# A change to a kernel

A Trainium2 kernel in raw Bass. Each change is traced through the code before it is run; then its result is given, and at the end why.

## The inputs

From the reference program:

~~~python
kernel_name = 'mk_xattn_seq_d1_seqx_r2_9a43aa'
~~~

The reference program's inputs, by name, type and shape:

~~~text
x: float32 [8, 512, 1024]
ctx_2048: float32 [8, 512, 1024]
mask_Bx1xSxS2_ff0: float32 [8, 1, 512, 512]
L0_xattn_Wq: float32 [1024, 1024]
L0_xattn_bq: float32 [1024]
L0_xattn_Wk: float32 [1024, 256]
L0_xattn_bk: float32 [256]
L0_xattn_Wv: float32 [1024, 256]
L0_xattn_bv: float32 [256]
L0_xattn_Wo: float32 [1024, 1024]
L0_xattn_bo: float32 [1024]
L0_xattn_gamma: float32 [1024]
L0_xattn_beta: float32 [1024]
~~~

## The kernel

This version passes the check below. Parts that the changes do not touch are left out, as marked.

~~~python
from contextlib import ExitStack
import concourse.bass as bass
from concourse import mybir
F32 = mybir.dt.float32
F32R = mybir.dt.float32r
ALU = mybir.AluOpType
# ... lines 7 to 28 stand in the diff
        put(-0.5, "load_stack")
# ... lines 30 to 39 stand in the diff
        for j in range(2):
            put(1.3 + j, "v_turn", j)
            put(2.2 + j, "v_out", j)
        for st in (2, 3):
            put(6.6 + 2 * (st - 2), "mask_turn", st)
            put(7.6 + 2 * (st - 2), "mask_out", st)
    if g == 7 and more:
        put(-0.7, "load_mask")
        for st in (0, 1):
            put(14.6 + 4 * st, "mask_turn", st)
# ... lines 50 to 57 stand in the diff
            x = first + gap * d
# ... lines 59 to 76 stand in the diff
    if last and g == 5:
        put(3.5, "recip", 0)
    return [e for _, _, e in sorted(at, key=lambda x: (x[0], x[1]))]
def prologue():
    at = []
    for src in range(2):
        at += [("x_load", src, 0), ("x_load", src, 1)]
        for d in range(8):
            at.append(("x_turn", src, d))
            if d + 2 < 8:
                at.append(("x_load", src, d + 2))
            at += [("x_hi", src, d), ("x_lo", src, d)]
        if src == 0:
# ... lines 90 to 99 stand in the diff
                at += [("mask_turn", m - 5), ("mask_out", m - 5)]
            if m >= 7:
                at += [("p1", i) for i in range(4 * (m - 7), min(4 * (m - 6), 16))]
            if m == 10:
                at += [("shift_neg",), ("shift_turn",), ("shift_out",)]
    return at
def attention_kernel(nc, x, ctx, mask, wq, bq, wk, bk, wv, bv, wo, bo, gamma, beta, out):
    B, L, D = x.shape
    S = ctx.shape[1]
    KV = wk.shape[1]
    HD = 32
    NG = KV // HD
    GH = D // KV
    KD = D // P
    LT, ST = L // P, S // P
    SCALE = float(HD) ** -0.5
    EPS = 1e-6
    NB = B
    assert (L, S, GH * HD, NG, KD) == (512, 512, P, 8, 8)
    STEPS = [timeline(g, True, False) for g in range(NG)]
    LAST = [timeline(g, False, True) for g in range(NG)]
    FIRST = prologue()
# ... lines 122 to 133 left out
        for g, step in enumerate(steps):
# ... lines 135 to 146 left out
    def use0(t, key):
        return FIRST0.index(key) + 1 if isinstance(t, int) and t < 0 else 20 * (t + 1) + BODY0.index(key) + 1
# ... lines 149 to 153 left out
    with ExitStack() as stack:
        def sb(name, shape, dt, where=stack):
            return where.enter_context(nc.sbuf_tensor(name, shape, dt))
        def sem(name):
            return stack.enter_context(nc.semaphore(name))
        def dram(name, shape, dt):
            return nc.dram_tensor(name, shape, dt, kind="Internal").ap()
        q_hi_d = dram("q_hi_d", [NB * NG, P, L], F32)
        q_lo_d = dram("q_lo_d", [NB * NG, P, L], F32)
        k_hi_d = dram("k_hi_d", [NB * 2, P, S], F32)
        k_lo_d = dram("k_lo_d", [NB * 2, P, S], F32)
        o_d = dram("o_d", [NB * NG, P, L], F32)
        r_d = dram("r_d", [NB * NG, GH, L], F32)
        ri_d = dram("ri_d", [NB * NG, GH, L], F32)
        w_hi = sb("w_hi", [P, KD, D + 2 * KV], F32R)
        w_lo = sb("w_lo", [P, KD, D + 2 * KV], F32R)
        xT_hi = sb("xT_hi", [P, KD, L], F32R)
        xT_lo = sb("xT_lo", [P, KD, L], F32R)
        x_raw = sb("x_raw", [P, 2, L], F32)
        ident = sb("ident", [P, P], F32)
        ones = sb("ones", [P, HD], F32)
        bq_c = sb("bq_c", [P, NG], F32)
        bq_s = sb("bq_s", [P, NG], F32)
        bkv_c = sb("bkv_c", [P, 4], F32)
        eps_c = sb("eps_c", [P, 1], F32)
# ... lines 179 to 185 stand in the diff
                return sb(name, shape, dt, first_part)
            mask_l = sb1("mask_l", [P, LT, S], F32)
            mask_s = sb1("mask_s", [P, ST, L], F32)
            probs = sb1("probs", [P, 8, L], F32)
# ... lines 190 to 200 stand in the diff
        y_sb = sb("y_sb", [P, 2, D], F32)
        z_sb = sb("z_sb", [P, 2, D], F32)
        bo_b = sb("bo_b", [P, D], F32)
        gamma_b = sb("gamma_b", [P, D], F32)
        beta_b = sb("beta_b", [P, D], F32)
        stats = sb("stats", [P, 2, 6], F32)
        mean_var = sb("mean_var", [P, 2], F32)
        std = sb("std", [P, 1], F32)
        rstd = sb("rstd", [P, 1], F32)
        bank = [stack.enter_context(nc.psum_tensor(f"bank{i}", [P, 512], F32)) for i in range(8)]
        S1, S2, O_ps, R_ps, C = bank[0:2], bank[2:4], bank[4], bank[5], bank[6:8]
        Y = bank[0:4]
        consts_ready = sem("consts_ready")
        biases_in = sem("biases_in")
        bias_scaled = sem("bias_scaled")
        w_in = [sem(f"w_in{i}") for i in range(8)]
        w_hi_done, w_lo_done = sem("w_hi_done"), sem("w_lo_done")
# ... lines 218 to 225 stand in the diff
        p1_done, max_done = sem("p1_done"), sem("max_done")
        neg_hi, neg_lo = sem("neg_hi"), sem("neg_lo")
# ... lines 228 to 234 stand in the diff
        rows_in = sem("rows_in")
        o_in = [sem(f"o_in{i}") for i in range(4)]
        normed, on_hi, on_lo = sem("normed"), sem("on_hi"), sem("on_lo")
        res_in = [sem("res_in0"), sem("res_in1")]
        res_bo = sem("res_bo")
        y_full, y_added = sem("y_full"), sem("y_added")
# ... lines 241 to 257 stand in the diff
            for g in range(NG):
                for e in STEPS[g]:
                    do(0, g, e)
            with eng.Fori(1, NB - 1) as t:
                for g in range(NG):
                    for e in STEPS[g]:
                        do(t, g, e)
            for g in range(NG):
                for e in LAST[g]:
# ... lines 267 to 272 stand in the diff
            if d >= 2:
                return use_c(t, d % 2, ("x_turn", src, d - 2))
            if src == 1:
                return use_c(t, d % 2, ("x_turn", 0, d + 6))
            if isinstance(t, int) and t < 0:
                return 0
            return use_c(t - 1, d % 2, ("x_turn", 1, d + 6))
        def mask_use(t, st):
            if st < 2:
                return use1(t - 1, ("mask_turn", st))
            return use1(t, ("mask_turn", st))
        def w_place(n):
            return (n // 2, (n % 2) * 512) if n < 16 else (n - 16, D)
        def rows_of(a, part):
            cut = NG * (NB - 1)
            r = (a[0:cut] if part == 0 else a[cut:NG * NB]).rearrange("g h l -> (g h l)")
# ... lines 289 to 295 left out
        def _(sp):
# ... lines 297 to 302 left out
            for k, n in enumerate(order):
                if k >= 8:
                    sp.wait_ge(w_lo_done, k - 7)
                for cols, src in w_piece(n):
                    sp.dma_start(probs[:, k % 8, cols], src).then_inc(w_in[k % 8], 16)
                if k == 0:
                    with nc.allow_non_contiguous_dma(reason="bias columns, once"):
                        sp.dma_start(bq_c[:, :], bq.rearrange("(g p) -> p g", p=P)).then_inc(biases_in, 16)
                        sp.dma_start(bkv_c[:, 0:2], bk.rearrange("(g p) -> p g", p=P)).then_inc(biases_in, 16)
                        sp.dma_start(bkv_c[:, 2:4], bv.rearrange("(g p) -> p g", p=P)).then_inc(biases_in, 16)
            def do(t, g, e):
                kind = e[0]
                if kind == "x_load":
                    src, d = e[1], e[2]
                    before = use_of_turn(t, src, d)
                    wait(sp, c_full[d % 2], before)
                    dram_in = (ctx, x)[src][t + 1].rearrange("(a p) d -> p a d", p=P)[:, :, d * P:(d + 1) * P]
                    sp.dma_start(x_raw[:, d % 2, :].rearrange("p (a d) -> p a d", a=LT), dram_in)\
                      .then_inc(x_in[d % 2], 16)
                elif kind == "load_mask":
# ... lines 323 to 341 stand in the diff
                    k_hi, k_lo = (a[kr][k0:k0 + HD, :] for a in (k_hi_d, k_lo_d))
                    for i, (q, k) in enumerate(((q_hi, k_hi), (q_lo, k_hi), (q_hi, k_lo))):
                        sp.dma_start(k_stack[b][HD * i:HD * (i + 1), :].bitcast(F32), k).then_inc(stack_in, 16)
                        sp.dma_start(q_stack[b][HD * i:HD * (i + 1), :, :].bitcast(F32), q).then_inc(stack_in, 16)
                elif kind == "shift_out":
                    G = group(t, g) + 1
                    b = (g + 1) % 2
                    wait(sp, c_free[1], use1(t, ("shift_turn", g)))
# ... lines 350 to 357 stand in the diff
                        sp.wait_ge(wo_lo_done, n - 1)
# ... lines 359 to 375 stand in the diff
            sp.dma_start(beta_b[:, :], beta.rearrange("(a d) -> a d", a=1).broadcast_to([P, D])).then_inc(rows_in, 16)
            def load_o(b, g):
                n = NG * b + g
                wait(sp, on_lo, n - 3)
                sp.dma_start(o_raw[:, g % 4, :], o_d[n]).then_inc(o_in[g % 4], 16)
                for h in range(GH):
                    sp.dma_start(r_inv[HD * h:HD * (h + 1), g % 4, :],
                                 ri_d[n][h:h + 1, :].broadcast_to([HD, L])).then_inc(o_in[g % 4], 16)
            def load_res(b, lt):
                T = LT * b + lt
                wait(sp, y_added, 2 * (T - 1))
                sp.dma_start(x_res[:, lt % 2, :], x[b, lt * P:(lt + 1) * P, :]).then_inc(res_in[lt % 2], 16)
            def store(b, lt):
                T = LT * b + lt
                sp.wait_ge(z_done, T + 1)
                sp.dma_start(out[b, lt * P:(lt + 1) * P, :], z_sb[:, lt % 2, :]).then_inc(z_stored[lt % 2], 16)
            sp.wait_ge(ri_stored, 16)
            for g in range(NG):
                load_o(0, g)
                if g == 3:
                    load_res(0, 0)
                    load_res(0, 1)
# ... lines 398 to 417 stand in the diff
        def _(pool):
            nc.gpsimd.memset(ident[:, :], 0.0).then_inc(consts_ready, 1)
            nc.gpsimd.memset(ones[:, :], 1.0).then_inc(consts_ready, 1)
            nc.gpsimd.memset(eps_c[:, :], EPS).then_inc(consts_ready, 1)
            for i in range(2):
                pool.wait_ge(consts_ready, 3 + i)
                nc.gpsimd.memset(k_stack[i][96:98, :].bitcast(F32), 1.0).then_inc(consts_ready, 1)
# ... lines 425 to 430 stand in the diff
                nc.gpsimd.tensor_tensor(w_lo[:, k, c:c + 512], x_raw[:, n % 2, :],
                                        w_hi[:, k, c:c + 512].bitcast(F32), ALU.subtract).then_inc(wo_lo_done, 1)
            def lo(b, g, odd):
                n = NG * b + g
                _, d_lo = halves(odd)
                d_hi, _ = halves(odd)
                pool.wait_ge(on_hi, n + 1)
                nc.gpsimd.tensor_tensor(d_lo[:, g, :], o_raw[:, g % 4, :], d_hi[:, g, :].bitcast(F32),
                                        ALU.subtract).then_inc(on_lo, 1)
            def residual(b, lt):
                T = LT * b + lt
                pool.wait_ge(res_in[lt % 2], 16 * (2 * b + lt // 2 + 1))
                nc.gpsimd.tensor_tensor(x_res[:, lt % 2, :], x_res[:, lt % 2, :], bo_b[:, :], ALU.add)\
                  .then_inc(res_bo, 1)
# ... lines 445 to 447 left out
            def batch_rows(b, odd, more):
                for lt in range(LT):
                    residual(b, lt)
                    if more:
                        lo(b + 1, 2 * lt, 1 - odd)
                        lo(b + 1, 2 * lt + 1, 1 - odd)
            with pool.Fori(0, NB // 2 - 1) as p:
                batch_rows(2 * p, 0, True)
                batch_rows(2 * p + 1, 1, True)
            batch_rows(NB - 2, 0, True)
            batch_rows(NB - 1, 1, False)
        @block.scalar
        def _(act):
            order = list(range(16, 24)) + list(range(16))
            count = [0] * 8
            for k, n in enumerate(order):
                count[k % 8] += 32 if n >= 16 else 16
                act.wait_ge(w_in[k % 8], count[k % 8])
                d, c = w_place(n)
                nc.scalar.activation(w_hi[:, d, c:c + 512], probs[:, k % 8, :], ACT.Copy).then_inc(w_hi_done, 1)
            act.wait_ge(biases_in, 48)
            nc.scalar.mul(bq_s[:, :], bq_c[:, :], SCALE).then_inc(bias_scaled, 1)
            act.wait_ge(bias_scaled, 1)
            def do(t, g, e):
                kind = e[0]
# ... lines 473 to 497 stand in the diff
                    wait(act, pv_done, 4 * NG * t)
                    nc.scalar.activation(v_sb[:, :, j * P:(j + 1) * P],
                                         C[1][:, :].rearrange("p (s d) -> p s d", s=ST), ACT.Copy)\
                      .then_inc(c_free[1], 1)
                elif kind == "mask_out":
                    st = e[1]
                    act.wait_ge(c_full[1], use1(t, ("mask_turn", st)))
                    nt = t + 1 if g == 7 else t
                    wait(act, masked, 128 * nt - 16 + 4 * st + 4 if not (isinstance(nt, int) and nt == 0) else 0)
                    nc.scalar.activation(mask_s[:, st, :], C[1][:, :], ACT.Copy).then_inc(c_free[1], 1)
                elif kind == "shift_out":
                    G = group(t, g) + 1
                    act.wait_ge(c_full[1], use1(t, ("shift_turn", g)))
                    wait(act, shift_in, 32 * G)
                    nc.scalar.activation(shift_rows[:, :], C[1][0:32, 0:P], ACT.Copy).then_inc(c_free[1], 1)
                elif kind == "p2":
                    i = e[1]
# ... lines 515 to 536 stand in the diff
                act.wait_ge(normed, n + 1)
                wait(act, y_full, 8 * (b - 1) if not (isinstance(b, int) and b == 0) else 0)
                nc.scalar.activation(d_hi[:, g, :], o_raw[:, g % 4, :], ACT.Copy).then_inc(on_hi, 1)
            def root(b, lt):
                T = LT * b + lt
                act.wait_ge(y_mv, T + 1)
                nc.scalar.activation(std[:, :], mean_var[:, 1:2], ACT.Sqrt, bias=eps_c[:, :]).then_inc(y_std, 1)
            for g in range(NG):
                hi(0, g, 0)
            def batch_rows(b, odd, more):
                for lt in range(LT):
                    if more:
                        hi(b + 1, 2 * lt, 1 - odd)
                        hi(b + 1, 2 * lt + 1, 1 - odd)
                    root(b, lt)
            batch_rows(0, 0, True)
            batch_rows(1, 1, True)
            with act.Fori(1, NB // 2 - 1) as p:
                batch_rows(2 * p, 0, True)
                batch_rows(2 * p + 1, 1, True)
            batch_rows(NB - 2, 0, True)
            batch_rows(NB - 1, 1, False)
        @block.vector
        def _(dve):
            order = list(range(16, 24)) + list(range(16))
            for k, n in enumerate(order):
                dve.wait_ge(w_hi_done, k + 1)
                d, c = w_place(n)
                nc.vector.tensor_tensor(w_lo[:, d, c:c + 512], probs[:, k % 8, :],
                                        w_hi[:, d, c:c + 512].bitcast(F32), ALU.subtract).then_inc(w_lo_done, 1)
            def do(t, g, e):
# ... lines 568 to 589 stand in the diff
                                                   scale=1.0, scalar=LOWEST, op0=ALU.add, op1=ALU.max,
                                                   accum_out=row_max[:, i:i + 1]).then_inc(max_done, 1)
                elif kind == "shift_neg":
                    G = group(t, g) + 1
                    dve.wait_ge(max_done, 16 * (G + 1))
                    if not (isinstance(t, int) and t < 0):
                        pt, pg = (t, g - 1) if g > 0 else (t - 1, NG - 1)
                        dve.wait_ge(c_full[1], use1(pt, ("shift_turn", pg)))
                    nc.vector.tensor_scalar(shift[:, 0:16], row_max[:, :], -1.0, None, ALU.mult).then_inc(neg_hi, 1)
                    dve.wait_ge(neg_hi, G + 1)
                    nc.vector.scalar_tensor_tensor(out=shift[:, 16:32], in0=row_max[:, :], scalar=-1.0,
                                                   in1=shift[:, 0:16].bitcast(F32), op0=ALU.mult, op1=ALU.subtract)\
                      .then_inc(neg_lo, 1)
                elif kind == "p2":
                    i = e[1]
                    st = i // 4
                    n = 16 * group(t, g) + i
                    if g == 0 and i % 4 == 0:
                        dve.wait_ge(c_free[1], mask_use(t, st))
                    dve.wait_ge(p2_done, n + 1)
                    nc.vector.tensor_tensor(S2[i % 2][:, :], S2[i % 2][:, :], mask_s[:, st, :], ALU.add)\
                      .then_inc(masked, 1)
                elif kind == "recip":
                    dve.wait_ge(r_in, 16)
                    nc.vector.reciprocal(sums[:, 0:EARLY], sums[:, 0:EARLY]).then_inc(r_done, 1)
            walk(dve, do)
            dve.wait_ge(r_in, 32)
            nc.vector.reciprocal(sums[:, EARLY:], sums[:, EARLY:]).then_inc(r_done, 1)
# ... lines 618 to 624 left out
            def rows(b, lt):
# ... lines 626 to 628 left out
                for c in range(2):
                    dve.wait_ge(y_full, 2 * T + c + 1)
                    nc.vector.tensor_tensor(y_sb[:, i, c * 512:(c + 1) * 512], Y[2 * i + c][:, :],
                                            x_res[:, i, c * 512:(c + 1) * 512], ALU.add).then_inc(y_added, 1)
# ... lines 633 to 635 left out
                dve.wait_ge(wo_hi_done, 16)
# ... lines 637 to 639 left out
                wait(dve, z_stored[i], 16 * (2 * b + lt // 2))
                nc.vector.scalar_tensor_tensor(out=z_sb[:, i, :], in0=y_sb[:, i, :], scalar=mean_var[:, 0:1],
                                               in1=gamma_b[:, :], op0=ALU.subtract, op1=ALU.mult).then_inc(y_cen, 1)
# ... lines 643 to 646 left out
                nc.vector.scalar_tensor_tensor(out=z_sb[:, i, :], in0=z_sb[:, i, :], scalar=rstd[:, :],
                                               in1=beta_b[:, :], op0=ALU.mult, op1=ALU.add).then_inc(z_done, 1)
            def batch_rows(b, more):
                for lt in range(LT):
                    if more:
                        norm(b + 1, 2 * lt)
                        norm(b + 1, 2 * lt + 1)
                    rows(b, lt)
# ... lines 655 to 659 left out
        def _(pe):
            pe.wait_ge(consts_ready, 6)
            def do(t, g, e):
                kind = e[0]
                if kind == "x_turn":
                    src, d = e[1], e[2]
                    c = d % 2
                    n = use_c(t, c, ("x_turn", src, d))
                    pe.wait_ge(x_in[c], 16 * (8 * (t + 1) + 4 * src + d // 2 + 1))
                    wait(pe, c_free[c], n - 1)
                    for a in range(LT):
                        mm = nc.tensor.transpose(C[c][:, a * P:(a + 1) * P], x_raw[:, c, a * P:(a + 1) * P],
                                                 ident[:, :])
                    mm.then_inc(c_full[c], 1)
                elif kind == "mm":
                    m, a, b = e[1], e[2], e[3]
                    col = D + m * P if m < 4 else (m - 4) * P
                    if a == 0:
# ... lines 678 to 681 left out
                        wait(pe, c_free[0], use0(t, ("mm", m)) - 1)
                        if m in (0, 4):
                            for c in range(2):
                                pe.wait_ge(c_free[c], use_c(t, c, ("x_turn", m // 4, 6 + c)))
                    for n in range(a, b):
                        d, part = n // 3, n % 3
                        w = (w_lo, w_hi, w_hi)[part]
                        xx = (xT_hi, xT_lo, xT_hi)[part]
                        mm = nc.tensor.matmul(C[0][:, :], w[:, d, col:col + P], xx[:, d, :],
                                              start=(n == 0), stop=(n == 23))
                    if b == 24:
                        mm.then_inc(c_full[0], 1)
                elif kind == "v_turn":
                    j = e[1]
                    n = use1(t, e)
                    wait(pe, c_free[1], n - 1)
                    if j == 0:
                        pe.wait_ge(c_free[0], use0(t - 1, ("mm", 3)))
                    for s in range(ST):
                        mm = nc.tensor.transpose(C[1][:, s * P:(s + 1) * P], vT_sb[:, j, s * P:(s + 1) * P],
                                                 ident[:, :])
                    mm.then_inc(c_full[1], 1)
                elif kind == "mask_turn":
                    st = e[1]
                    n = use1(t, e)
                    wait(pe, c_free[1], n - 1)
                    if st == 0:
                        pe.wait_ge(mask_in, 16 * (t + 2))
                    for a in range(LT):
                        mm = nc.tensor.transpose(C[1][:, a * P:(a + 1) * P], mask_l[:, a, st * P:(st + 1) * P],
                                                 ident[:, :])
                    mm.then_inc(c_full[1], 1)
                elif kind == "shift_turn":
                    G = group(t, g) + 1
                    wait(pe, c_free[1], use1(t, ("shift_turn", g)) - 1)
                    pe.wait_ge(neg_lo, G + 1)
                    nc.tensor.transpose(C[1][0:32, 0:P], shift[:, :].bitcast(F32), ident[:, :])\
                      .then_inc(c_full[1], 1)
                elif kind == "p1":
                    i = e[1]
                    G = group(t, g) + 1
                    b = (g + 1) % 2
                    h, lt = i // 4, i % 4
                    if i == 0:
                        pe.wait_ge(stack_in, 96 * (G + 1))
                    wait(pe, max_done, 16 * G + i - 1)
                    nc.tensor.matmul(S1[i % 2][:, :], q_stack[b][0:96, h, lt * P:(lt + 1) * P], k_stack[b][0:96, :],
                                     start=True, stop=True).then_inc(p1_done, 1)
                elif kind == "p2":
                    i = e[1]
                    G = group(t, g)
                    b = g % 2
                    st, h = i // 4, i % 4
                    if i == 0:
                        pe.wait_ge(shift_in, 32 * (G + 1))
                    wait(pe, exp_done, 16 * G + i - 1)
                    nc.tensor.matmul(S2[i % 2][:, :], k_stack[b][0:98, st * P:(st + 1) * P], q_stack[b][0:98, h, :],
# ... lines 739 to 761 stand in the diff
                pe.wait_ge(on_lo, NG * (b + 1))
                for lt in range(LT):
                    T = LT * b + lt
                    i = lt % 2
                    for c in range(2):
                        if isinstance(b, int) and b == 0 and lt < 2:
                            pe.wait_ge(exp_done, 16 * NG * NB)
                            pe.wait_ge(max_done, 16 * NG * NB)
                        else:
                            pe.wait_ge(y_added, 2 * (T - 2) + c + 1)
                        for k in range(KD):
                            for n, (o, w) in enumerate(((d_hi, w_lo), (d_lo, w_hi), (d_hi, w_hi))):
                                mm = nc.tensor.matmul(Y[2 * i + c][:, :], o[:, k, lt * P:(lt + 1) * P],
                                                      w[:, k, c * 512:(c + 1) * 512],
                                                      start=(k == 0 and n == 0), stop=(k == KD - 1 and n == 2))
                        mm.then_inc(y_full, 1)
# ... lines 778 to 784 left out
def kernel(**inputs):
# ... lines 786 to 791 left out
    for name in _INS:
        a = _np.ascontiguousarray(inputs[name])
        arrays[f"in_{name}_dram"] = a
        args.append(nc.dram_tensor(f"in_{name}_dram", a.shape, _mybir.dt.from_np(a.dtype), kind="ExternalInput").ap())
    shape = inputs["x"].shape
    args.append(nc.dram_tensor("out_0_dram", shape, _mybir.dt.float32, kind="ExternalOutput").ap())
# ... lines 798 to 800 left out
~~~

## The check

Each version is built for the chip and then run in the instruction-level simulator with its race detector on. The run must end, and the outputs must be finite and agree with the reference within bounds. A version can fail by a data race, a semaphore race, a deadlock, NaN or inf, wrong values, a read of memory that it has not written, or a refusal by the build. The simulator fills memory that was never written with NaN and refuses most reads of bytes that still belong to an earlier tile. The race detector takes semaphore waits and drains, with what follows from them, as order. Queue order serves between TensorE's matmuls and transposes, except in the row-tile case below; on another engine it does not order a compute instruction's write after an earlier compute instruction's read, whatever the distance. It also counts as data races, when nothing orders them, two engines on one PSUM bank and 32-partition quadrant, reads included; two matmuls from different row tiles of one tiling mode into one bank and quadrant; and two Pool instructions in which different Q7 cores both read or both write the same 16 partitions, the cores being counted from each operand's start partition. A wait on an engine's compute instruction covers its earlier compute instructions. Most reads of SBUF or PSUM bytes last written under another tensor's name are refused, padding included.

## Change 1, to the kernel above

~~~diff
--- before.py
+++ after.py
@@ -7,22 +7,17 @@
 ACT = mybir.ActivationFunctionType
 P = 128
 LOWEST = -3.4028234e38
+HEAD, TAIL = 5, 7
 def timeline(g, project, last):
     at = []
     def put(pos, *entry):
         at.append((pos, len(at), entry))
     more = not (last and g == 7)
-    p2_at, p1_at = [], []
-    pos = 0
-    for _ in range(6):
-        p2_at.append(pos)
-        pos += 1
-    for n in range(21):
-        (p2_at if n % 4 == 3 else p1_at).append(pos)
-        pos += 1
-    for _ in range(5):
-        p2_at.append(pos)
-        pos += 1
+    mixed = 32 - HEAD - TAIL
+    inner = 16 - HEAD - TAIL
+    p2_at = list(range(HEAD)) + [HEAD + (mixed * (n + 1)) // (inner + 1) - 1 for n in range(inner)] + \
+        list(range(32 - TAIL, 32))
+    p1_at = [pos for pos in range(32) if pos not in p2_at]
     for i, x in enumerate(p2_at):
         put(x, "p2", i)
     if more:
@@ -30,10 +25,12 @@
         for i, x in enumerate(p1_at):
             put(x, "p1", i)
         put(p1_at[-1] + 0.4, "shift_neg")
-        put(29.5, "shift_turn")
-        put(30.5, "shift_out")
+        put(p2_at[-TAIL] + 0.6, "shift_turn")
+        put(p2_at[-TAIL + 1] + 0.6, "shift_out")
     put(p2_at[1] + 0.1, "pv_before")
-    put(p2_at[3] + 0.1, "out_group")
+    put(p2_at[2] + 0.1, "out_before")
+    put(p2_at[3] + 0.1, "sums_before")
+    put(p2_at[7] + 0.1, "sums_out_before")
     for st in range(3):
         put(p2_at[4 * st + 5] + 0.1, "pv", st)
     if g == 0:
@@ -50,8 +47,8 @@
             put(16.6 + 4 * st, "mask_out", st)
     if project and g in (0, 3):
         src = g // 3
-        first = 11.0 if g == 0 else 1.0
-        gap = (31.0 - first - 3) / 8
+        first = 11.0 if g == 0 else 3.0
+        gap = (31.0 - first - 1) / 8
         for d in range(2):
             put(-0.4, "x_load", src, d)
         for d in range(8):
@@ -59,18 +56,24 @@
             put(x, "x_turn", src, d)
             if d + 2 < 8:
                 put(x + 0.01, "x_load", src, d + 2)
-            put(x + 1.2, "x_hi", src, d)
-            put(x + 1.9, "x_lo", src, d)
+            put(x + 1.0, "x_hi", src, d)
+            put(x + 1.5, "x_lo", src, d)
     if project and g in (1, 2, 4, 5, 6, 7):
-        j0 = 2 * (g - 1) if g < 3 else 4 + 2 * (g - 4)
-        for a in range(2):
-            m = j0 + a
-            for n in range(12):
-                put(16 * a + n + 0.5, "mm", m, 2 * n, 2 * n + 2)
-            kind = "v_keep" if m in (2, 3) else "split"
-            put(16 * a + 12.7, kind, m)
-            if kind == "split":
-                put(16 * a + 14.2, "split_lo", m)
+        m = 2 * (g - 1) if g < 3 else 4 + 2 * (g - 4)
+        where = [-0.2] * 6
+        for pos in range(32):
+            alone = pos < HEAD or pos >= 32 - TAIL
+            where += [pos + 0.5] * (2 if alone else 1)
+        where = where[:24] + where[-24:]
+        for n in range(0, 48, 2):
+            put(where[n], "mm", m + n // 24, n % 24, n % 24 + 2)
+        put(where[23] + 0.7, "keep", m, 0)
+        put(where[23] + 1.4, "split", m, 0)
+    if g in (2, 3, 5, 6, 7, 0) and (project or g == 0):
+        m = {2: 1, 3: 3, 5: 5, 6: 7, 7: 9, 0: 11}[g]
+        back = 1 if g == 0 else 0
+        put(0.6, "keep", m, back)
+        put(1.2, "split", m, back)
     if last and g in (1, 2, 3, 4):
         for n in range(4):
             put(4.5 + 7 * n, "wo_hi_lo", 4 * (g - 1) + n)
@@ -90,10 +93,7 @@
             at.append(("load_mask",))
         for m in (range(4) if src == 0 else range(4, 12)):
             at.append(("mm", m, 0, 24))
-            if m in (2, 3):
-                at.append(("v_keep", m))
-            else:
-                at += [("split", m), ("split_lo", m)]
+            at += [("keep", m, 0), ("split", m, 0)]
             if m == 4:
                 at.append(("load_stack",))
             if m in (5, 6):
@@ -179,7 +179,9 @@
         row_max = sb("row_max", [P, 4 * GH], F32)
         shift = sb("shift", [P, 2 * 4 * GH], F32R)
         shift_rows = sb("shift_rows", [2 * 4 * GH, P], F32R)
-        sums = sb("sums", [P, NG * NB * GH * L // P], F32)
+        vT_sb = sb("vT_sb", [P, 2, S], F32)
+        sums = vT_sb[:, :, :].rearrange("p a s -> p (a s)")
+        assert NG * NB * GH * L // P == 2 * S
         EARLY = NG * (NB - 1) * GH * L // P
         with ExitStack() as first_part:
             def sb1(name, shape, dt):
@@ -190,11 +192,10 @@
             q_stack = [sb1(f"q_stack{i}", [98, GH, L], F32R) for i in range(2)]
             k_stack = [sb1(f"k_stack{i}", [98, S], F32R) for i in range(2)]
             v_sb = sb1("v_sb", [P, ST, KV], F32)
-            vT_sb = sb1("vT_sb", [P, 2, S], F32)
+            part = sb1("part", [P, L], F32)
             part_hi = sb1("part_hi", [P, L], F32R)
-            part_lo = sb1("part_lo", [P, L], F32R)
-            o_sb = sb1("o_sb", [P, L], F32)
-            r_sb = sb1("r_sb", [P, L], F32)
+            acc = sb1("acc", [P, GH, L], F32)
+            out_sb = sb1("out_sb", [P, L], F32)
         o_raw = sb("o_raw", [P, 4, L], F32)
         r_inv = sb("r_inv", [P, 4, L], F32)
         x_res = sb("x_res", [P, 2, D], F32)
@@ -218,8 +219,8 @@
         x_in = [sem("x_in0"), sem("x_in1")]
         c_full = [sem("c_full0"), sem("c_full1")]
         c_free = [sem("c_free0"), sem("c_free1")]
-        hi_done = sem("hi_done")
-        biased = sem("biased")
+        x_hi_done = sem("x_hi_done")
+        part_hi_done, part_lo_done = sem("part_hi_done"), sem("part_lo_done")
         qk_stored = sem("qk_stored")
         mask_in = sem("mask_in")
         stack_in = sem("stack_in")
@@ -228,7 +229,8 @@
         shift_in = sem("shift_in")
         p2_done, masked, exp_done = sem("p2_done"), sem("masked"), sem("exp_done")
         pv_done = sem("pv_done")
-        o_out, o_stored = sem("o_out"), sem("o_stored")
+        acc_done, sum_done = sem("acc_done"), sem("sum_done")
+        o_out, r_out, out_stored = sem("o_out"), sem("r_out"), sem("out_stored")
         wo_in = [sem("wo_in0"), sem("wo_in1")]
         wo_hi_done, wo_lo_done = sem("wo_hi_done"), sem("wo_lo_done")
         r_in, r_done, ri_stored = sem("r_in"), sem("r_done"), sem("ri_stored")
@@ -241,17 +243,18 @@
         y_stat, y_mv, y_std, y_rstd, y_cen = (sem(n) for n in ("y_stat", "y_mv", "y_std", "y_rstd", "y_cen"))
         z_done = sem("z_done")
         z_stored = [sem("z_stored0"), sem("z_stored1")]
-        HI_PER_BATCH = 16 + 2 + 8
-        HI_ORDER = [e for e in FIRST if e[0] in ("x_hi", "split")]
-        assert HI_ORDER == [e for step in STEPS for e in step if e[0] in ("x_hi", "split")]
-        SPLITS = [e[1] for e in HI_ORDER if e[0] == "split"]
-        def hi_no(t, e):
-            return HI_PER_BATCH * (t + 1) + HI_ORDER.index(e) + 1
+        SPLITS = [0, 1, 4, 5, 6, 7, 8, 9, 10, 11]
+        def x_hi_no(t, src, d):
+            return 2 * KD * (t + 1) + KD * src + d + 1
         def split_no(t, m):
             return 10 * (t + 1) + SPLITS.index(m) + 1
         def wait(eng, s, value):
             if not (isinstance(value, int) and value <= 0):
                 eng.wait_ge(s, value)
+        def counted_ahead(eng, *values):
+            for v in values:
+                if not isinstance(v, int):
+                    eng.lower_val(v)
         def walk(eng, do):
             for e in FIRST:
                 do(-1, NG - 1, e)
@@ -267,6 +270,10 @@
                     do(NB - 1, g, e)
         def group(t, g):
             return NG * t + g
+        def first(t, g):
+            return isinstance(t, int) and t == 0 and g == 0
+        def made_before(t, e):
+            return isinstance(t, int) and t == 0 and e[2] == 1
         def use_c(t, c, key):
             return use0(t, key) if c == 0 else use1(t, key)
         def use_of_turn(t, src, d):
@@ -323,19 +330,21 @@
                     wait(sp, max_done, 128 * (t + 1))
                     sp.dma_start(mask_l[:, :, :], mask[t + 1, 0].rearrange("(a p) s -> p a s", p=P))\
                       .then_inc(mask_in, 16)
-                elif kind == "split_lo":
-                    m = e[1]
-                    wait(sp, c_free[0], use0(t, ("mm", m)))
+                elif kind == "split" and e[1] not in (2, 3) and not made_before(t, e):
+                    m, nt = e[1], t - e[2]
+                    sp.wait_ge(part_lo_done, split_no(nt, m))
                     hi_dst, lo_dst = (k_hi_d, k_lo_d) if m < 2 else (q_hi_d, q_lo_d)
-                    row = 2 * (t + 1) + m if m < 2 else NG * (t + 1) + m - 4
+                    row = 2 * (nt + 1) + m if m < 2 else NG * (nt + 1) + m - 4
                     sp.dma_start(hi_dst[row], part_hi[:, :].bitcast(F32)).then_inc(qk_stored, 16)
-                    sp.dma_start(lo_dst[row], part_lo[:, :].bitcast(F32)).then_inc(qk_stored, 16)
+                    sp.dma_start(lo_dst[row], part[:, :]).then_inc(qk_stored, 16)
                 elif kind == "load_stack":
                     G = group(t, g) + 1
                     b = (g + 1) % 2
-                    wait(sp, p2_done, 16 * (G - 1))
                     nt, ng = (t, g + 1) if g + 1 < NG else (t + 1, 0)
-                    wait(sp, qk_stored, 32 * split_no(nt - 1, 4 + ng))
+                    counts = 16 * (G - 1), 32 * split_no(nt - 1, 4 + ng)
+                    counted_ahead(sp, *counts)
+                    wait(sp, p2_done, counts[0])
+                    wait(sp, qk_stored, counts[1])
                     q_hi, q_lo = (a[G].rearrange("(h d) l -> d h l", h=GH) for a in (q_hi_d, q_lo_d))
                     kr = 2 * nt + ng // 4
                     k0 = HD * (ng % 4)
@@ -350,8 +359,10 @@
                     for r in range(2):
                         sp.dma_start(q_stack[b][96 + r:97 + r, :, :].bitcast(F32),
                                      shift_rows[16 * r:16 * (r + 1), :].bitcast(F32)).then_inc(shift_in, 16)
-                elif kind == "out_group" and not (isinstance(t, int) and t == 0 and g == 0):
-                    store_group(group(t, g) - 1)
+                elif kind == "out_before" and not first(t, g):
+                    store_o(group(t, g) - 1)
+                elif kind == "sums_out_before" and not first(t, g):
+                    store_r(group(t, g) - 1)
                 elif kind == "wo_hi_lo":
                     n = e[1]
                     if n >= 2:
@@ -359,17 +370,20 @@
                     sp.dma_start(x_raw[:, n % 2, :], wo[(n // 2) * P:(n // 2 + 1) * P,
                                                         (n % 2) * 512:(n % 2 + 1) * 512]).then_inc(wo_in[n % 2], 16)
                 elif kind == "recip":
-                    sp.wait_ge(o_stored, 32 * NG * (NB - 1))
+                    sp.wait_ge(out_stored, 32 * NG * (NB - 1))
                     sp.dma_start(sums[:, 0:EARLY], rows_of(r_d, 0)).then_inc(r_in, 16)
                     sp.wait_ge(r_done, 1)
                     sp.dma_start(rows_of(ri_d, 0), sums[:, 0:EARLY]).then_inc(ri_stored, 16)
-            def store_group(G):
-                sp.wait_ge(o_out, 2 * (G + 1))
-                sp.dma_start(o_d[G], o_sb[:, :]).then_inc(o_stored, 16)
-                sp.dma_start(r_d[G], r_sb[0:P:HD, :]).then_inc(o_stored, 16)
+            def store_o(G):
+                sp.wait_ge(o_out, G + 1)
+                sp.dma_start(o_d[G], out_sb[:, :]).then_inc(out_stored, 16)
+            def store_r(G):
+                sp.wait_ge(r_out, G + 1)
+                sp.dma_start(r_d[G], out_sb[0:P:HD, :]).then_inc(out_stored, 16)
             walk(sp, do)
-            store_group(NB * NG - 1)
-            sp.wait_ge(o_stored, 32 * NG * NB)
+            store_o(NB * NG - 1)
+            store_r(NB * NG - 1)
+            sp.wait_ge(out_stored, 32 * NG * NB)
             sp.dma_start(sums[:, EARLY:], rows_of(r_d, 1)).then_inc(r_in, 16)
             sp.dma_start(bo_b[:, :], bo.rearrange("(a d) -> a d", a=1).broadcast_to([P, D])).then_inc(rows_in, 16)
             sp.dma_start(gamma_b[:, :], gamma.rearrange("(a d) -> a d", a=1).broadcast_to([P, D])).then_inc(rows_in, 16)
@@ -398,20 +412,26 @@
             sp.wait_ge(r_done, 2)
             sp.dma_start(rows_of(ri_d, 1), sums[:, EARLY:]).then_inc(ri_stored, 16)
             sp.wait_ge(ri_stored, 32)
-            def batch_rows(b, more):
+            load_o(1, 0)
+            load_o(1, 1)
+            def batch_rows(b, more, further):
                 for lt in range(LT):
-                    if more:
-                        load_o(b + 1, 2 * lt)
-                        load_o(b + 1, 2 * lt + 1)
+                    if lt < 3 and more:
+                        load_o(b + 1, 2 * lt + 2)
+                        load_o(b + 1, 2 * lt + 3)
+                    if lt == 3 and further:
+                        load_o(b + 2, 0)
+                        load_o(b + 2, 1)
                     store(b, lt)
-                    if lt + 2 < LT:
+                    if lt >= 2 and more:
+                        load_res(b + 1, lt - 2)
+                    elif lt < 2:
                         load_res(b, lt + 2)
-                    elif more:
-                        load_res(b + 1, lt - 2)
-            batch_rows(0, True)
-            with sp.Fori(1, NB - 1) as b:
-                batch_rows(b, True)
-            batch_rows(NB - 1, False)
+            batch_rows(0, True, True)
+            with sp.Fori(1, NB - 2) as b:
+                batch_rows(b, True, True)
+            batch_rows(NB - 2, True, False)
+            batch_rows(NB - 1, False, False)
             sp.wait_ge(z_stored[0], 16 * 2 * NB)
             sp.wait_ge(z_stored[1], 16 * 2 * NB)
         @block.gpsimd
@@ -425,6 +445,24 @@
             pool.wait_ge(consts_ready, 5)
             nc.gpsimd.affine_select(out=ident[:, :], in_=ident[:, :], compare_op=ALU.not_equal, fill=1.0, base=0,
                                     pattern=[[-1, P]], channel_multiplier=1).then_inc(consts_ready, 1)
+            def do(t, g, e):
+                kind = e[0]
+                if kind == "split" and e[1] not in (2, 3) and not made_before(t, e):
+                    pool.wait_ge(part_hi_done, split_no(t - e[2], e[1]))
+                    nc.gpsimd.tensor_tensor(part[:, :], part[:, :], part_hi[:, :].bitcast(F32), ALU.subtract)\
+                      .then_inc(part_lo_done, 1)
+                elif kind == "p2" and e[1] >= 4:
+                    i = e[1]
+                    G = group(t, g)
+                    st, h = i // 4, i % 4
+                    if st == 1 and h == 0:
+                        wait(pool, sum_done, G)
+                    if st >= 2:
+                        pool.wait_ge(acc_done, 12 * G + 4 * (st - 2) + h + 1)
+                    pool.wait_ge(exp_done, 16 * G + i + 1)
+                    nc.gpsimd.tensor_tensor(acc[:, h, :], probs[:, h, :] if st == 1 else acc[:, h, :],
+                                            probs[:, 4 * (st % 2) + h, :], ALU.add).then_inc(acc_done, 1)
+            walk(pool, do)
             for n in range(16):
                 pool.wait_ge(wo_hi_done, n + 1)
                 k, c = n // 2, (n % 2) * 512
@@ -473,25 +511,21 @@
                 if kind == "x_hi":
                     src, d = e[1], e[2]
                     act.wait_ge(c_full[d % 2], use_c(t, d % 2, ("x_turn", src, d)))
-                    nc.scalar.activation(xT_hi[:, d, :], C[d % 2][:, :], ACT.Copy).then_inc(hi_done, 1)
-                elif kind == "split":
-                    m = e[1]
-                    act.wait_ge(c_full[0], use0(t, ("mm", m)))
-                    n = split_no(t, m)
-                    if m < 2:
-                        nc.scalar.activation(C[0][:, :], C[0][:, :], ACT.Identity, bias=bkv_c[:, m:m + 1])\
-                          .then_inc(biased, 1)
+                    nc.scalar.activation(xT_hi[:, d, :], C[d % 2][:, :], ACT.Copy).then_inc(x_hi_done, 1)
+                elif kind == "keep" and not made_before(t, e):
+                    m, nt = e[1], t - e[2]
+                    act.wait_ge(c_full[0], use0(nt, ("mm", m)))
+                    if m in (2, 3):
+                        nc.scalar.activation(vT_sb[:, m - 2, :], C[0][:, :], ACT.Identity, bias=bkv_c[:, m:m + 1])\
+                          .then_inc(c_free[0], 1)
                     else:
-                        nc.scalar.activation(C[0][:, :], C[0][:, :], ACT.Identity, scale=SCALE,
-                                             bias=bq_s[:, m - 4:m - 3]).then_inc(biased, 1)
-                    act.wait_ge(biased, n)
-                    wait(act, qk_stored, 32 * (n - 1))
-                    nc.scalar.activation(part_hi[:, :], C[0][:, :], ACT.Copy).then_inc(hi_done, 1)
-                elif kind == "v_keep":
-                    m = e[1]
-                    act.wait_ge(c_full[0], use0(t, ("mm", m)))
-                    nc.scalar.activation(vT_sb[:, m - 2, :], C[0][:, :], ACT.Identity, bias=bkv_c[:, m:m + 1])\
-                      .then_inc(c_free[0], 1)
+                        wait(act, qk_stored, 32 * (split_no(nt, m) - 1))
+                        scale, bias = (1.0, bkv_c[:, m:m + 1]) if m < 2 else (SCALE, bq_s[:, m - 4:m - 3])
+                        nc.scalar.activation(part[:, :], C[0][:, :], ACT.Identity, scale=scale, bias=bias)\
+                          .then_inc(c_free[0], 1)
+                elif kind == "split" and e[1] not in (2, 3) and not made_before(t, e):
+                    act.wait_ge(c_free[0], use0(t - e[2], ("mm", e[1])))
+                    nc.scalar.activation(part_hi[:, :], part[:, :], ACT.Copy).then_inc(part_hi_done, 1)
                 elif kind == "v_out":
                     j = e[1]
                     act.wait_ge(c_full[1], use1(t, ("v_turn", j)))
@@ -515,22 +549,30 @@
                     n = 16 * group(t, g) + i
                     act.wait_ge(masked, n + 1)
                     wait(act, pv_done, 4 * group(t, g) + i // 4 - 1)
+                    st, h = i // 4, i % 4
+                    wait(act, acc_done, 12 * group(t, g) + (h - 7, h - 3, h + 1, h + 1)[st])
                     nc.scalar.activation(probs[:, i % 8, :], S2[i % 2][:, :], ACT.Exp).then_inc(exp_done, 1)
-                elif kind == "out_group" and not (isinstance(t, int) and t == 0 and g == 0):
-                    out_group(group(t, g) - 1)
+                elif kind == "out_before" and not first(t, g):
+                    out_o(group(t, g) - 1)
+                elif kind == "sums_out_before" and not first(t, g):
+                    out_r(group(t, g) - 1)
                 elif kind == "wo_hi_lo":
                     n = e[1]
                     act.wait_ge(wo_in[n % 2], 16 * (n // 2 + 1))
                     k, c = n // 2, (n % 2) * 512
                     act.wait_ge(c_full[0], 20 * NB)
                     nc.scalar.activation(w_hi[:, k, c:c + 512], x_raw[:, n % 2, :], ACT.Copy).then_inc(wo_hi_done, 1)
-            def out_group(G):
+            def out_o(G):
                 act.wait_ge(pv_done, 4 * (G + 1))
-                wait(act, o_stored, 32 * G)
-                nc.scalar.activation(o_sb[:, :], O_ps[:, :], ACT.Copy).then_inc(o_out, 1)
-                nc.scalar.activation(r_sb[:, :], R_ps[:, :], ACT.Copy).then_inc(o_out, 1)
+                wait(act, out_stored, 32 * G)
+                nc.scalar.activation(out_sb[:, :], O_ps[:, :], ACT.Copy).then_inc(o_out, 1)
+            def out_r(G):
+                act.wait_ge(sum_done, G + 1)
+                act.wait_ge(out_stored, 32 * G + 16)
+                nc.scalar.activation(out_sb[:, :], R_ps[:, :], ACT.Copy).then_inc(r_out, 1)
             walk(act, do)
-            out_group(NB * NG - 1)
+            out_o(NB * NG - 1)
+            out_r(NB * NG - 1)
             def hi(b, g, odd):
                 n = NG * b + g
                 d_hi, _ = halves(odd)
@@ -568,22 +610,16 @@
                 kind = e[0]
                 if kind == "x_lo":
                     src, d = e[1], e[2]
-                    dve.wait_ge(hi_done, hi_no(t, ("x_hi", src, d)))
+                    dve.wait_ge(x_hi_done, x_hi_no(t, src, d))
                     nc.vector.tensor_tensor(xT_lo[:, d, :], C[d % 2][:, :], xT_hi[:, d, :].bitcast(F32),
                                             ALU.subtract).then_inc(c_free[d % 2], 1)
-                elif kind == "split_lo":
-                    m = e[1]
-                    dve.wait_ge(hi_done, hi_no(t, ("split", m)))
-                    nc.vector.tensor_tensor(part_lo[:, :], C[0][:, :], part_hi[:, :].bitcast(F32),
-                                            ALU.subtract).then_inc(c_free[0], 1)
                 elif kind == "p1":
                     i = e[1]
                     n = 16 * (group(t, g) + 1) + i
                     h, lt = i // 4, i % 4
                     if i == 0:
                         dve.wait_ge(mask_in, 16 * (t + 2) if g == 7 else 16 * (t + 1))
-                    if not isinstance(n, int):
-                        dve.lower_val(n + 1)
+                    counted_ahead(dve, n + 1)
                     dve.wait_ge(w_hi_done, 24)
                     dve.wait_ge(p1_done, n + 1)
                     nc.vector.tensor_tensor_reduce(out=S1[i % 2][:, :], in0=S1[i % 2][:, :], in1=mask_l[:, lt, :],
@@ -739,23 +775,30 @@
                                      start=True, stop=True).then_inc(p2_done, 1)
                 elif kind == "pv":
                     pv(t, group(t, g), g, e[1])
-                elif kind == "pv_before" and not (isinstance(t, int) and t == 0 and g == 0):
+                elif kind == "sums_before" and not first(t, g):
+                    sums_over_keys(group(t, g) - 1)
+                elif kind == "pv_before" and not first(t, g):
                     pv(t, group(t, g) - 1, (g - 1) % NG, 3)
             def pv(t, G, g, st):
                 pe.wait_ge(exp_done, 16 * G + 4 * st + 4)
                 if st == 0:
-                    wait(pe, o_out, 2 * G)
+                    wait(pe, o_out, G)
                     if g == 0:
                         pe.wait_ge(c_free[1], use1(t, ("v_turn", 1)))
                 for h in range(GH):
                     mm = nc.tensor.matmul(O_ps[HD * h:HD * (h + 1), :], v_sb[:, st, HD * g:HD * (g + 1)],
                                           probs[:, 4 * (st % 2) + h, :], start=(st == 0), stop=(st == ST - 1))
+                mm.then_inc(pv_done, 1)
+            def sums_over_keys(G):
+                pe.wait_ge(acc_done, 12 * (G + 1))
+                wait(pe, r_out, G)
                 for h in range(GH):
-                    mm = nc.tensor.matmul(R_ps[HD * h:HD * (h + 1), :], ones[:, :], probs[:, 4 * (st % 2) + h, :],
-                                          start=(st == 0), stop=(st == ST - 1))
-                mm.then_inc(pv_done, 1)
+                    mm = nc.tensor.matmul(R_ps[HD * h:HD * (h + 1), :], ones[:, :], acc[:, h, :],
+                                          start=True, stop=True)
+                mm.then_inc(sum_done, 1)
             walk(pe, do)
             pv(NB - 1, NB * NG - 1, NG - 1, 3)
+            sums_over_keys(NB * NG - 1)
             pe.wait_ge(wo_lo_done, 16)
             def batch_rows(b, odd):
                 d_hi, d_lo = halves(odd)
~~~

### Trace

1. Hunks in order.
 - `timeline`: p2 positions become 0..4, five mixed, 25..31; `shift_turn`/`shift_out` move; `out_group` becomes `out_before`, `sums_before`, `sums_out_before`.
 - x_turn spacing changes (src 1 starts at 3.0).
 - mm pieces are spread by `where`, starting at -0.2; `keep`/`split` replace `v_keep`/`split_lo`; the second m's keep is put in the next group at 0.6 (`back` for m=11).
 - Prologue: `keep`, `split` after each mm.
 - SBUF: `sums` becomes a view of `vT_sb`; `part`, `acc` [P,4,L], `out_sb` replace `part_lo`, `o_sb`, `r_sb`.
 - Semaphores: `x_hi_done`, `part_hi_done`, `part_lo_done`, `acc_done`, `sum_done`, `r_out`, `out_stored`.
 - SP: stores of part/part_hi, `store_o`/`store_r`, load_o order. Pool: part minus part_hi, and accumulation of probs. ACT: keep, split, out_o, out_r. DVE: x_lo counter, split_lo removed. PE: `sums_over_keys` into R_ps once per group.

2. Positions. HEAD=5, TAIL=7 give mixed=20 and inner=4, so the comprehension yields positions 8, 12, 16, 20 (5+20·1/5-1=8, and so on). p2_at then has 5+4+7=16 entries and p1_at 16. The count of five inner entries in step 1 was wrong; four is right, and `p2_at[4*st+5]` up to index 13 exists.

3. Probs reuse. ACT p2 waits `acc_done` at 12G+(h-7, h-3, h+1, h+1)[st]. Slot h in st=0 was last read by Pool in group G-1, st=2, as add 12(G-1)+4+h+1 = 12G+h-7. Slot 4+h in st=1 was read by st=3 as 12(G-1)+8+h+1 = 12G+h-3. Slots in st=2 and st=3 were read by st=1, add 12G+h+1. All match. PE's reads are covered by `pv_done` at 4G+st-1.

4. acc chain on Pool. The race detector takes semaphore waits and drains, not Pool's queue order, as order, so the read after write needs a wait or an explicit drain: `acc_done, 12 * G + 4 * (st - 2) + h + 1` names exactly the preceding add on that h. The overwrite in the next group waits `sum_done, G`, incremented after the last PE read. Closed. Pool touches no PSUM: part, part_hi, acc and probs are all SBUF.

5. part and part_hi. Keep n waits `qk_stored` 32(n-1), so both earlier stores have ended. Split waits c_free[0] at its own use, which keep increments. Pool waits part_hi_done n; SP waits part_lo_done n before both stores. The waits are on full totals, as the Trainium skill asks for DMA semaphores. Closed.

6. out_sb. out_o waits `out_stored` 32G, out_r waits 32G+16, and SP sends the o store before the r store. R_ps: sums_over_keys waits `r_out, G`. O_ps: st 0 waits `o_out, G`. Closed. `sums` shares vT_sb's own name; the recip DMA waits for `out_stored` 32·NG·(NB-1), well after vT's last turn.

7. Order of the splits. Keeps come in m order 0,1 (g=1, g=2), 2,3, 4,5 and so on to 11 in the next batch's g=0. SPLITS agrees. For the first batch `made_before` skips m=11 in g=0, which the prologue did. load_stack at g=6 wants `split_no(t-1, 11)`, made in the current batch's g=0. Closed.

8. mm positions. `where` has 6 + 12·2 + 20 = 50 entries. The first 24 are six at -0.2, two each at 0.5..4.5, one each at 5.5..12.5. The last 24 run from 15.5 to 31.5. So in g=2 the pieces mm(2,0,2), mm(2,2,4), mm(2,4,6) stand at -0.2, before p2 0 at 0. The first m's keep is at 12.5+0.7 = 13.2, before the second m's start at 15.5. Is the first m's start equally safe against the previous group's second keep?

9. PE at g=2, t=0. With a == 0 it executes `wait(pe, c_free[0], use0(t, ("mm", m)) - 1)`. Uses of C[0] per batch: 8 even x_turns and 12 mm, 20 in all. In order: prologue 20, g=0's four even turns 21..24, mm 0 is 25, mm 1 is 26, mm 2 is 27. The wait is c_free[0] >= 26. The increments available are 20 + 4 (x_lo) + 1 (keep 0) = 25. The 26th is keep(1).

10. Where is keep(1)? `m = {2: 1, ...}[g]`, `put(0.6, "keep", m, back)`: in g=2 at 0.6, on ACT. ACT's events in g=2 are sorted: p2 0 at position 0 comes before 0.6. ACT's p2 0 runs `act.wait_ge(masked, n + 1)` with n = 16·2 = 32, so masked >= 33. ACT is one in-order queue, so keep(1) cannot pass this wait.

11. Who makes masked 33? DVE's p2 0 of group 2, after `dve.wait_ge(p2_done, n + 1)`, 33. Who makes p2_done 33? PE's p2 0 of group 2 at position 0, which stands behind mm(2,0,2) at -0.2. PE is stopped there on c_free[0] >= 26. The loop is PE mm 2 -> ACT keep 1 -> ACT p2 0 -> DVE p2 0 -> PE p2 0 -> PE mm 2.

12. Could any other line open it? No other increment of c_free[0] can come before keep(1): x_lo for src 1 needs x_turns in g=3, later on PE. Lines 678 to 681 are left out, but the printed wait stands directly in the body of `if a == 0`, so it runs whatever they hold. Only the prologue's keeps, which do not stand behind p2 events, escape this. g=1 also escapes: mm 0 at -0.2 waits only on x_lo 28.6 to 29.1 of g=0 (turn d=7 at 27.625, x_lo 1.5 later), which needs no event of g=1.

13. Earlier failures before group 2? Prologue keeps and splits precede no p2. Groups 0 and 1 carry the chains of steps 3 to 6, all ordered. The mm pieces of group 1 finish at 31.5, after which PE enters group 2 and stops.

14. Forecast: the new buffers and counters are ordered as far as the printed lines show, but the wait of step 9 in group 2 of the first batch closes a cycle across PE, ACT and DVE on every schedule. The run should halt there with no output. The same pattern recurs at g=5 with m=5 and m=6.

Verdict before the run: it deadlocks (chance of passing: 4 in 100).

### Result

The version deadlocked.

~~~text
DeadlockException: Deadlock detected!
simulate(): machine quiescent with 23 timeline(s) still parked — deadlock:
  core 0 I-1642: parked on SemWait { wait: SyncWait { sync_type: semaphore, id: 120, ant_name: Some("part_hi_done"), wait_mode: sem_ge_imm, wait_value: Some(12), wait_reg: None }, receive_overhead_ns: 35 }
  core 0 I-227: parked on SemWait { wait: SyncWait { sync_type: semaphore, id: 121, ant_name: Some("part_lo_done"), wait_mode: sem_ge_imm, wait_value: Some(12), wait_reg: None }, receive_overhead_ns: 0 }
  core 0 I-3302: parked on SemWait { wait: SyncWait { sync_type: semaphore, id: 131, ant_name: Some("masked"), wait_mode: sem_ge_imm, wait_value: Some(33), wait_reg: None }, receive_overhead_ns: 4 }
  core 0 I-6456: parked on SemWait { wait: SyncWait { sync_type: semaphore, id: 130, ant_name: Some("p2_done"), wait_mode: sem_ge_imm, wait_value: Some(33), wait_reg: None }, receive_overhead_ns: 7 }
  core 0 I-9853: parked on SemWait { wait: SyncWait { sync_type: semaphore, id: 117, ant_name: Some("c_free0"), wait_mode: sem_ge_imm, wait_value: Some(26), wait_reg: None }, receive_overhead_ns: 29 }
[cut]
~~~

## Trying a fix

Steps 9 to 11 hold: PE waits for c_free0 26, ACT for masked 33, DVE for p2_done 33; part_hi_done and part_lo_done 12 starve behind keep(1). The list is cut. A second cycle waits: SP needs `wo_lo_done, n - 1` inside LAST, while Pool supplies it only after `walk(pool, do)`.

~~~diff
--- before.py
+++ after.py
@@ -73,5 +73,5 @@
         m = {2: 1, 3: 3, 5: 5, 6: 7, 7: 9, 0: 11}[g]
         back = 1 if g == 0 else 0
-        put(0.6, "keep", m, back)
+        put(-0.3, "keep", m, back)
         put(1.2, "split", m, back)
     if last and g in (1, 2, 3, 4):
@@ -463,10 +463,11 @@
                     nc.gpsimd.tensor_tensor(acc[:, h, :], probs[:, h, :] if st == 1 else acc[:, h, :],
                                             probs[:, 4 * (st % 2) + h, :], ALU.add).then_inc(acc_done, 1)
+                elif kind == "wo_hi_lo":
+                    n = e[1]
+                    pool.wait_ge(wo_hi_done, n + 1)
+                    k, c = n // 2, (n % 2) * 512
+                    nc.gpsimd.tensor_tensor(w_lo[:, k, c:c + 512], x_raw[:, n % 2, :],
+                                            w_hi[:, k, c:c + 512].bitcast(F32), ALU.subtract).then_inc(wo_lo_done, 1)
             walk(pool, do)
-            for n in range(16):
-                pool.wait_ge(wo_hi_done, n + 1)
-                k, c = n // 2, (n % 2) * 512
-                nc.gpsimd.tensor_tensor(w_lo[:, k, c:c + 512], x_raw[:, n % 2, :],
-                                        w_hi[:, k, c:c + 512].bitcast(F32), ALU.subtract).then_inc(wo_lo_done, 1)
             def lo(b, g, odd):
                 n = NG * b + g
~~~

At -0.3, keep(1) needs only mm 1 and the store of m=0, both from group 1, so ACT frees C[0] before p2 0 and the early mm pieces may stay at -0.2. The same holds for m=5, 7 and 9. Pool now forms each wo low part at its own entry, which SP's later loads need; counts stay at 16. The risk is a race or an unordered count that the early halt hid. Chance of passing: 77 in 100.

The patched version passed the check.

The run confirms the two edits together; neither was run alone, and the patched version was not run on a chip. The patch cures both cycles. It keeps the six `-0.2` entries and the deferred second keep, only earlier on ACT: `keep` stands at -0.3, ahead of `p2` 0 instead of behind it. Starting the mm pieces after `p2` 0 and `keep` would be another place to mend.

## Why change 1 failed

The deciding rule comes from the code: when waits between in-order queues form a cycle, none of them can be met. The Trainium skill's TensorE page keeps matmuls in program order and ScalarE and VectorE strict FIFO, so a chip would hang too. Before the change, `split_lo` freed the bank at 30.2 of g=1, and the next group's first mm stood at 0.5.

The second fault falls under the same rule. In the last batch SP's n=2 entry at 18.5 of g=1 waits for the first Pool subtraction, ahead of `shift_out` at 26.6. PE's `p2` 0 of g=2 needs that `shift_out`, and Pool's walk needs the exps behind that `p2`. Before the change Pool had no walk and took each piece of wo as it came.

The trace in hindsight. Steps 9 to 11 decided it and hold. Step 1's "five mixed" is false: inner is 4, as step 2 corrects. Step 12's "x_lo 28.6 to 29.1" is false: the last two x_lo stand at 26.75 and 29.125; 28.625 is x_hi. Its "Only the prologue's keeps" is false as well: the keeps of m=3 in g=3 and m=11 in g=0 stand behind `p2` 0, but those groups have no mm piece at -0.2, so no cycle closes there. Step 13's "precede no p2" is false: prologue events precede every p2. Step 12 named lines 678 to 681 as left out; the result settles that they do not matter.

The trace missed the second cycle, which the first try named. No run showed it by itself, because the first halt came earlier; the patched version, with the Pool subtraction moved into `do`, passed.

To carry over. When work on a shared bank is moved across a group boundary, compare on each in-order queue the freeing instruction's place with the next user's wait and with whatever stands ahead of the freeing instruction. When a queue gains a walk of its own, do the same for the work left behind it.
